# A change to a kernel

A Trainium2 kernel in raw Bass. Each change is traced through the code before it is run; then its result is given, and at the end why.

## The inputs

The reference program's inputs, by name, type and shape:

~~~text
x: float32 [8, 256, 256]
ctx_768: float32 [8, 120, 192]
L0_attn_filt: float32 [512]
L0_xattn_Wq: float32 [256, 1024]
L0_xattn_Wk: float32 [192, 1024]
L0_xattn_Wv: float32 [192, 1024]
L0_xattn_Wo: float32 [1024, 256]
L0_xattn_bo: float32 [256]
L0_xattn_q_down: float32 [256, 32]
L0_xattn_q_up: float32 [32, 1024]
L0_xattn_q_alpha: float32 [1]
L0_xattn_k_down: float32 [192, 32]
L0_xattn_k_up: float32 [32, 1024]
L0_xattn_k_alpha: float32 [1]
L0_xattn_v_down: float32 [192, 32]
L0_xattn_v_up: float32 [32, 1024]
L0_xattn_v_alpha: float32 [1]
L0_xattn_o_down: float32 [1024, 32]
L0_xattn_o_up: float32 [32, 256]
L0_xattn_o_alpha: float32 [1]
L0_xattn_Wk_ipa: float32 [192, 1024]
L0_xattn_Wv_ipa: float32 [192, 1024]
L0_ffn_router_w: float32 [256, 8]
L0_ffn_router_b: float32 [8]
L0_ffn_W1: float32 [8, 256, 128]
L0_ffn_b1: float32 [8, 128]
L0_ffn_W2: float32 [8, 128, 256]
L0_ffn_b2: float32 [8, 256]
L1_attn_norm_w: float32 [256]
L1_attn_skip_w: float32 [512, 256]
L1_attn_in_w: float32 [512, 256]
L1_attn_conv_w: float32 [512, 4]
L1_attn_conv_b: float32 [512]
L1_attn_wd1: float32 [64, 512]
L1_attn_wd2: float32 [512, 64]
L1_attn_wd2_b: float32 [512]
L1_attn_wb: float32 [16, 512]
L1_attn_wc: float32 [16, 512]
L1_attn_A_log: float32 [512, 16]
L1_attn_W_D: float32 [512]
L1_attn_out_w: float32 [256, 512]
L1_xattn_Wq: float32 [256, 256]
L1_xattn_bq: float32 [256]
L1_xattn_Wk: float32 [192, 256]
L1_xattn_bk: float32 [256]
L1_xattn_Wv: float32 [192, 256]
L1_xattn_bv: float32 [256]
L1_xattn_Wo: float32 [256, 256]
L1_xattn_bo: float32 [256]
L1_ffn_q_node_w: float32 [15, 256]
L1_ffn_q_node_b: float32 [15]
L1_ffn_q_w1: float32 [16, 256, 64]
L1_ffn_q_b1: float32 [16, 64]
L1_ffn_q_w2: float32 [16, 64, 256]
L1_ffn_q_b2: float32 [16, 256]
L1_ffn_k_node_w: float32 [15, 256]
L1_ffn_k_node_b: float32 [15]
L1_ffn_k_w1: float32 [16, 256, 64]
L1_ffn_k_b1: float32 [16, 64]
L1_ffn_k_w2: float32 [16, 64, 256]
L1_ffn_k_b2: float32 [16, 256]
L1_ffn_v_node_w: float32 [15, 256]
L1_ffn_v_node_b: float32 [15]
L1_ffn_v_w1: float32 [16, 256, 64]
L1_ffn_v_b1: float32 [16, 64]
L1_ffn_v_w2: float32 [16, 64, 256]
L1_ffn_v_b2: float32 [16, 256]
~~~

## The kernel

This version passes the check below. Parts that the changes do not touch are left out, as marked.

~~~python
import concourse.bass as bass
from concourse import mybir
from contextlib import ExitStack
NB, T, D = 8, 256, 256
P = 128
NT, ND = T // P, D // P
KEYS, IPA = 120, 4
TEXT = KEYS - IPA
CTX = 192
CH = CTX // 2
RANK = 32
H0, DH0 = 16, 64
M0 = H0 * DH0 // P
H1, DH1 = 16, 16
EXPERTS, EF = 8, 128
DI, NS, DTR, KC = 512, 16, 64, 4
NM = DI // P
# ... lines 18 to 21 left out
COLS = {}
# ... lines 23 to 26 left out
    COLS[_name] = (_at, _at + _n)
    _at += _n
NCOLS = _at
# ... lines 30 to 35 left out
NROWS = _at
class Ring:
    def __init__(self, leading, trailing, banks=4):
        self.order, self.bank, self.use = {}, {}, {}
# ... lines 40 to 60 left out
RING_A = Ring(
# ... lines 62 to 66 left out
RING_B = Ring(
# ... lines 68 to 71 left out
TILES = [(t, g) for t in range(NT) for g in range(4)]
# ... lines 73 to 76 left out
SEGMENTS_A = (["conv", "x1", "x1T"] + four("q") + grid("S")[:5] + ["norm0"] + grid("S")[5:]
              + ["PT0", "norm1", "O0", "PT1", "O1", "y1a", "y1", "x2", "x2T", "router", "h0", "gates", "h1", "h2", "h3", "gelu", "maskT"]
              + four("mb") + ["y2a", "y2", "x3"])
SEGMENTS_M = (["rms", "xr", "xrT", "u", "skip", "taps0", "taps1", "gate", "low rank", "delta", "dtx"]
              + [s for n in range(NS) for s in ((f"state{n}", f"add{n-1}") if n else ("state0",))] + ["add15", "y", "my", "x4"])
# ... lines 82 to 90 stand in the diff
        na, nb = ours.index(stop_a, a) + 1 - a, theirs.index(stop_b, b) + 1 - b
        for n in range(na + nb):
            if (n + 1) * na // (na + nb) > n * na // (na + nb):
                order.append(ours[a])
                a += 1
            else:
                order.append(theirs[b])
# ... lines 98 to 105 stand in the diff
        for n, half in enumerate(halves):
            while coming[n] == segment:
# ... lines 108 to 125 stand in the diff
    fp32, bf16, u32 = mybir.dt.float32, mybir.dt.bfloat16, mybir.dt.uint32
    ALU, ACT, AX = mybir.AluOpType, mybir.ActivationFunctionType, mybir.AxisListType
# ... lines 128 to 132 left out
    with ctx:
        def sb(name, shape, dt=fp32, stack=ctx):
            return stack.enter_context(nc.sbuf_tensor(name, shape, dt))
        def sem(name):
            return ctx.enter_context(nc.semaphore(name))
# ... lines 138 to 149 left out
        Cols = sb("Cols", [P, NCOLS]); Rows = sb("Rows", [P, NROWS])
        Aneg = sb("Aneg", [P, NM, NS]); half = sb("half", [P, 4]); lora = sb("lora", [P, 4])
        xin = sb("xin", [P, NT, D])
        def col(name, n):
            a = COLS[name][0] + n
            return Cols[:, a:a + 1]
        def row(name):
            return Rows[:, ROWS[name][0]:ROWS[name][1]]
# ... lines 158 to 177 stand in the diff
        if True:
            r = sb("r", [P, NT, D], stack=st)
            x1 = sb("x1", [P, NT, D], stack=st); x1b = sb("x1b", [P, NT, D], stack=st)
            x1T = sb("x1T", [P, ND, T], stack=st)
            qT = sb("qT", [P, M0, T], stack=st)
# ... lines 183 to 204 left out
        if True:
            rB = sb("rB", [P, NT, D], stack=st)
# ... lines 207 to 209 left out
            bnB = sb("bnB", [P, NT, 6], stack=st); mvB = sb("mvB", [P, NT, 2], stack=st)
            var_B = sb("var_B", [P, NT], stack=st); rstd_B = sb("rstd_B", [P, NT], stack=st)
# ... lines 212 to 217 stand in the diff
                dt_ = sb("dt_", [P, NM, T], stack=mm); dtx = sb("dtx", [P, NM, T], stack=mm)
                hs = sb("hs", [P, 3, NM, T], stack=mm)
                acc = sb("acc", [P, NM, T], stack=mm)
                gate = sb("gate", [P, NM, T], stack=mm)
                bcr, dbc = hs[0:64, 0, 0], hs[0:DTR, 2, 0]
                sp = hs[:, 1]
# ... lines 224 to 231 left out
                P3 = sb("P3", [P, NT, T], stack=mm); P3T = sb("P3T", [P, NT, T], stack=mm)
# ... lines 233 to 235 left out
        setup_full = sem("setup_full"); setup_act = sem("setup_act"); setup_dve = sem("setup_dve")
        setup_pool = sem("setup_pool"); setup_init = sem("setup_init")
        slot_stored = [sem(f"slot_stored{s}") for s in range(SLOTS)]
        v2_stored = [sem(f"v2_stored{s}") for s in range(2)]
# ... lines 240 to 253 left out
        sq_done = sem("sq_done"); xr_ready = sem("xr_ready"); conv_ready = sem("conv_ready")
        xs_ready = sem("xs_ready"); dbc_ready = sem("dbc_ready"); bc_hi = sem("bc_hi"); bc3_ready = sem("bc3_ready")
        dt_act = sem("dt_act"); dt_ready = sem("dt_ready"); dA_ready = sem("dA_ready")
# ... lines 257 to 263 stand in the diff
        def bB(name):
            return psB[:, RING_B.bank[name], :]
# ... lines 266 to 290 left out
        def stored_by(n, s):
            return sum(16 * (NB if name[0] == "vi" else 1) for name in STAGED[:n]
                       if name[0] != "v2" and SLOT[name] % SLOTS == s)
        @block.sync
        def _(sp):
            def load_x(b):
                src = x[bass.ts(b, 1)] if not isinstance(b, int) else x[b:b + 1]
                sp.dma_start(xin[:], src.rearrange("o (t p) d -> p (o t) d", p=P)).then_inc(x_loaded, 16)
# ... lines 299 to 314 stand in the diff
            def load_fw2(j):
                sp.dma_start(FW2[:], fw2[j].rearrange("(m p) n -> p m n", p=P)).then_inc(fw2_loaded, 16)
# ... lines 317 to 319 left out
            for s, loads in setup_loads.items():
                for dst, src in loads:
                    sp.dma_start(dst, src).then_inc(setup_loaded[s], 16)
            for dst, src in weights:
                sp.dma_start(dst, src).then_inc(weights_loaded, 16)
# ... lines 325 to 337 stand in the diff
                    sp.dma_start(k0_all[4 * f:4 * f + 4, m * P:(m + 1) * P, :].rearrange("b p j -> p b j"),
                                 Stage[:, s, 0:4 * KEYS].rearrange("p (b j) -> p b j", j=KEYS)).then_inc(slot_stored[s], 16)
                elif name[0] == "v":
                    _, b, f = name
                    sp.dma_start(v0_all[b, 0:TEXT, f * 512:(f + 1) * 512], Stage[0:TEXT, s, :]).then_inc(slot_stored[s], 16)
                elif name[0] == "vi":
                    f = name[1]
                    for b in range(NB):
                        sp.dma_start(v0_all[b, TEXT:KEYS, f * 512:(f + 1) * 512],
                                     Stage[IPA * b:IPA * (b + 1), s, :]).then_inc(slot_stored[s], 16)
                else:
# ... lines 349 to 360 stand in the diff
                load_x(nxt)
            def first_attention(o_taken, nxt):
                sp.wait_ge(free_A[RING_A.bank["O", 1, 1]], o_taken)
                load_kv(nxt)
            def second_attention(o2_taken, nxt):
                sp.wait_ge(free_A[RING_A.bank["o", 1]], o2_taken)
                load_kv2(nxt)
# ... lines 368 to 374 left out
            def o_counts(a):
                return RING_A.turn(("O", 1, 1), a) + 1
            def rest_counts(b):
                return (RING_A.turn(("o", 1), b) + 1, [RING_B.turn(("hid", j, 3), b) + 1 for j in range(3)],
                        [RING_B.turn(("out", j, 0), b) + 1 for j in range(3)])
# ... lines 380 to 404 stand in the diff
            for s in free_A + free_B:
                po.sem_inc(s, 1)
            po.sem_inc(out_stored, 16)
            po.sem_inc(x6_ready, 1)
            po.sem_inc(x3_ready, 1)
# ... lines 410 to 421 stand in the diff
            po.wait_ge(setup_init, 1)
# ... lines 423 to 426 left out
            def pool_A(i):
                yield "conv"
                rsqrt("A", i * 3)
                yield "x1"
                po.wait_ge(x1_ready, i + 1)
                nc.gpsimd.tensor_tensor(x1b[:], x1[:], row("x0_bo").unsqueeze(1).broadcast_to([P, NT, D]), ALU.add)\
                    .then_inc(x1b_ready, 1)
                for t in range(NT):
                    yield f"norm{t}"
                    po.wait_ge(den_ready, i * NT + (t + 1))
                    nc.gpsimd.tensor_tensor(Pr[:, t, :, 0:TEXT], Pr[:, t, :, 0:TEXT],
                                            rden[:, t, 0, :].unsqueeze(2).broadcast_to([P, H0, TEXT]), ALU.mult)
                    nc.gpsimd.tensor_tensor(Pr[:, t, :, TEXT:KEYS], Pr[:, t, :, TEXT:KEYS],
                                            rden[:, t, 1, :].unsqueeze(2).broadcast_to([P, H0, IPA]), ALU.mult)\
                        .then_inc(probs_ready, 1)
                yield "y1"
                rsqrt("A", i * 3 + 1)
                yield "y2"
                rsqrt("A", i * 3 + 2)
# ... lines 446 to 451 stand in the diff
                        po.wait_ge(acc_ready, i + 1)
                    po.wait_ge(free_B[RING_B.bank["bc", n]], RING_B.turn(("bc", n), i) + 1)
# ... lines 454 to 460 stand in the diff
                yield "my"
                rsqrt("M", i * 2 + 1)
            def pool_X(i):
                yield "x4T"
                po.wait_ge(x4_ready, i + 1)
                nc.gpsimd.tensor_tensor(x4b[:], x4[:], row("x1_bo").unsqueeze(1).broadcast_to([P, NT, D]), ALU.add)\
                    .then_inc(x4b_ready, 1)
                yield "y3"
                rsqrt("X", i)
            def pool_F(i):
                yield "y4"
# ... lines 472 to 482 stand in the diff
            act.wait_ge(setup_loaded["lora"], 16 * len(setup_loads["lora"]))
# ... lines 484 to 494 stand in the diff
                if name[0] == "ki":
                    nc.scalar.activation(Kip[:], ps[:, 0:M0 * NB * IPA].rearrange("p (m b j) -> p m b j", m=M0, b=NB),
                                         ACT.Copy).then_inc(setup_act, 1)
                    act.wait_ge(setup_act, 1)
                elif name[0] == "k":
                    _, m, f = name
# ... lines 501 to 504 left out
                elif name[0] == "v":
                    nc.scalar.activation(Stage[0:KEYS, s, :], ps[0:KEYS, :], ACT.Copy).then_inc(setup_act, 1)
                elif name[0] == "vi":
                    nc.scalar.activation(Stage[0:NB * IPA, s, :], ps[0:NB * IPA, :], ACT.Copy).then_inc(setup_act, 1)
# ... lines 509 to 514 stand in the diff
                act.wait_ge(full_A, RING_A.filled(name, i))
            def take_B(name, i):
                act.wait_ge(full_B, RING_B.filled(name, i))
            def act_A(i):
# ... lines 519 to 559 left out
            def act_M(i):
                c = 0
                def link(ins):
                    nonlocal c
                    c += 1
                    ins.then_inc(links_act_M, 1)
                    act.wait_ge(links_act_M, i * LINKS_ACT_M + c)
# ... lines 567 to 585 left out
                for g in range(2):
# ... lines 587 to 596 stand in the diff
                act.wait_ge(bc_hi, i + 1)
                nc.scalar.activation(dbc, bB("dbc")[0:DTR, 0:T], ACT.Copy).then_inc(dbc_ready, 1)
# ... lines 599 to 620 left out
            def act_X(i):
# ... lines 622 to 647 left out
                nc.scalar.activation(o2T[:].rearrange("p k t -> p (k t)"), bA("oT"), ACT.Copy)\
# ... lines 649 to 654 stand in the diff
                yield "selT"
# ... lines 656 to 671 left out
                for t in range(NT):
                    last = nc.scalar.activation(P3[:, t], bB("S3")[:, t * T:(t + 1) * T], ACT.Exp, bias=nm3[:, t:t + 1],
                                                scale=D ** -0.5, accum_out=den3[:, t:t + 1])
                last.then_inc(free_B[RING_B.bank["S3"]], 1)
                yield "P3"
# ... lines 677 to 688 stand in the diff
            vec = nc.vector
            dve.wait_ge(setup_loaded["lora"], 16 * len(setup_loads["lora"]))
            vec.tensor_scalar(lora[:], Cols[:, COLS["alpha"][0]:COLS["alpha"][1]], 1.0 / RANK, None, ALU.mult)\
# ... lines 692 to 701 stand in the diff
                    dve.wait_ge(setup_loaded[s], 16 * len(setup_loads[s]))
                elif name == ("mq", 0, 0):
                    dve.wait_ge(weights_loaded, 16 * N_WEIGHTS)
                if kind == "v2":
                    if f == 0:
                        dve.wait_ge(setup_pool, 2)
                    if f >= 2:
                        dve.wait_ge(v2_stored[f % 2], 16 * (f // 2))
# ... lines 710 to 716 stand in the diff
                else:
# ... lines 718 to 723 stand in the diff
            dve.wait_ge(a_exp, 1)
            vec.tensor_scalar(Aneg[:], Aneg[:], -1.0, None, ALU.mult).then_inc(setup_vec, 1)
            dve.wait_ge(setup_init, 1)
            def tools(part, i):
                if part in "AX":
                    full, free, ring, rows_, bns, mvs, variance, rstd = full_A, free_A, RING_A, r, bn, mv, var_A, rstd_A
# ... lines 730 to 732 left out
                def link(ins):
                    nonlocal c
                    c += 1
                    ins.then_inc(links_vec[part], 1)
                    dve.wait_ge(links_vec[part], i * LINKS_VEC[part] + c)
                def take(name):
                    dve.wait_ge(full, ring.filled(name, i))
                def give(ins, name):
                    ins.then_inc(free[ring.bank[name]], 1)
# ... lines 742 to 758 left out
                return link, lambda: c, take, give, given, statistics, scale
            def dve_A(i):
# ... lines 761 to 766 stand in the diff
                given("conv")
# ... lines 768 to 775 left out
                for t, g in TILES:
                    if (t, g) == (1, 1):
                        yield "norm0"
                        normalisers(0)
                    yield f"S{t}{g}"
                    take(("S", t, g))
                    hs4 = slice(4 * g, 4 * g + 4)
                    s4 = bA(("S", t, g))[:, 0:4 * KEYS].rearrange("p (h j) -> p h j", j=KEYS)
                    vec.tensor_reduce(mx[:, t, 0, hs4], s4[:, :, 0:TEXT], AX.X, ALU.max)
                    link(vec.tensor_reduce(mx[:, t, 1, hs4], s4[:, :, TEXT:KEYS], AX.X, ALU.max))
                    vec.tensor_tensor(Pr[:, t, hs4, 0:TEXT], s4[:, :, 0:TEXT],
                                      mx[:, t, 0, hs4].unsqueeze(2).broadcast_to([P, 4, TEXT]), ALU.subtract)
# ... lines 788 to 795 left out
                give(vec.tensor_tensor(r[:].rearrange("p t d -> p (t d)"), bA("y1"),
                                       x1b[:].rearrange("p t d -> p (t d)"), ALU.add), "y1")
# ... lines 798 to 853 left out
            def dve_M(i):
# ... lines 855 to 890 left out
                vec.scalar_tensor_tensor(dt_[:].rearrange("p m t -> p (m t)"), dt_[:].rearrange("p m t -> p (m t)"), 0.0,
# ... lines 892 to 911 stand in the diff
                vec.tensor_tensor(yT, acc[:], gate[:], ALU.mult).then_inc(yT_ready, 1)
# ... lines 913 to 923 left out
            def dve_X(i):
                link, linked, take, give, given, statistics, scale = tools("X", i)
                for t, g in TILES:
                    yield f"T{t}{g}"
                    take(("S2", t, g))
                    hs4 = slice(4 * g, 4 * g + 4)
                    s4 = bA(("S2", t, g))[:, 0:4 * KEYS].rearrange("p (h j) -> p h j", j=KEYS)
                    link(vec.tensor_reduce(mx2[:, t, hs4], s4, AX.X, ALU.max))
                    give(vec.tensor_tensor(Pr2[:, t, hs4], s4, mx2[:, t, hs4].unsqueeze(2).broadcast_to([P, 4, KEYS]),
                                           ALU.subtract), ("S2", t, g))
                for t in range(NT):
                    yield f"o{t}"
                    take(("o", t))
                    o = bA(("o", t))[:, 0:H1 * (DH1 + 1)].rearrange("p (h d) -> p h d", d=DH1 + 1)
                    link(vec.reciprocal(rd2[:, t], o[:, :, DH1]))
                    give(vec.tensor_tensor(o2[:, t], o[:, :, 0:DH1], rd2[:, t].unsqueeze(2).broadcast_to([P, H1, DH1]),
                                           ALU.mult), ("o", t))
                yield "y3"
                take("y3")
                dve.wait_ge(x4b_ready, i + 1)
                give(vec.tensor_tensor(r[:].rearrange("p t d -> p (t d)"), bA("y3"),
                                       x4b[:].rearrange("p t d -> p (t d)"), ALU.add), "y3")
# ... lines 946 to 951 stand in the diff
                link, linked, take, give, given, statistics, scale = tools("F", i)
# ... lines 953 to 983 left out
                vec.tensor_scalar(nm3[:], mx3[:], -(D ** -0.5), None, ALU.mult).then_inc(mx3_ready, 1)
                yield "P3"
# ... lines 986 to 994 stand in the diff
                statistics()
# ... lines 996 to 1020 stand in the diff
                    pe.wait_ge(weights_loaded, 16 * N_WEIGHTS)
# ... lines 1022 to 1059 left out
                else:
                    b = name[1]
                    for c in range(2):
# ... lines 1063 to 1070 stand in the diff
                def room(name):
                    pe.wait_ge(free[ring.bank[name]], ring.turn(name, i))
                def taken(name):
                    pe.wait_ge(free[ring.bank[name]], ring.turn(name, i) + 1)
                def full(ins):
                    ins.then_inc(fulls, 1)
# ... lines 1077 to 1084 left out
            def pe_A(i):
# ... lines 1086 to 1095 left out
                for g in range(4):
# ... lines 1097 to 1100 left out
                    for m in (2 * g, 2 * g + 1):
                        for k in range(ND):
                            last = mm(bA(("q", g))[:, (m % 2) * T:(m % 2 + 1) * T], Wq[:, k, m * P:(m + 1) * P],
                                      x1T[:, k], start=k == 0, stop=k == 1)
                    full(last)
                for t, g in TILES:
                    yield f"S{t}{g}"
                    if t == g == 0:
                        pe.wait_ge(kv_loaded, i * 16 * LOADS[0] + 16 * LOADS[0])
# ... lines 1110 to 1118 stand in the diff
                    pe.wait_ge(probs_ready, i * NT + (t + 1))
                    for g in range(4):
                        room(("PT", t, g))
# ... lines 1122 to 1239 left out
            def pe_X(i):
# ... lines 1241 to 1247 left out
                for m in range(ND):
                    for k in range(ND):
                        last = mm(bA("q2")[:, m * T:(m + 1) * T], Wq2[:, k, m * P:(m + 1) * P], x4T[:, k],
                                  start=k == 0, stop=k == 1)
                full(last)
                for t, g in TILES:
                    yield f"T{t}{g}"
                    if t == g == 0:
# ... lines 1256 to 1264 stand in the diff
                    for g in range(4):
                        room(("PT2", t, g))
# ... lines 1267 to 1292 left out
            def pe_F(i):
# ... lines 1294 to 1365 left out
                for t in range(NT):
                    for k in range(NT):
# ... lines 1368 to 1379 stand in the diff
    import ml_dtypes
# ... lines 1381 to 1444 left out
~~~

## The check

Each version is built for the chip and then run in the instruction-level simulator with its race detector on. The run must end, and the outputs must be finite and agree with the reference within bounds. A version can fail by a data race, a semaphore race, a deadlock, NaN or inf, wrong values, a read of memory that it has not written, or a refusal by the build. The simulator fills memory that was never written with NaN and refuses most reads of bytes that still belong to an earlier tile.

## Change 1, to the kernel above

~~~diff
--- before.py
+++ after.py
@@ -82,9 +82,11 @@
 SEGMENTS_X = ["x4T", "qx"] + grid("T") + ["QT0", "o0", "QT1", "o1", "oT", "y3", "x5"]
 SEGMENTS_F = (["x5T", "node", "tree", "selT"]
               + [s for j in range(3) for s in four(f"net{j}") + [f"out{j}a", f"out{j}"]] + ["S3", "P3", "y4", "x6"])
-PAIRS = [("y3", "dtx"), ("x5", "state2"), ("q3", "y"), ("norm0", "x4"), ("x3", "x6")]
+PAIRS = [("x4T", "x5T"), ("T13", "net10"), ("x5", "out1"), ("norm0", "x6"), ("O1", "state4"), ("x2T", "state7"), ("x3", "x4")]
+OPENING_PAIRS = [("conv", "late3"), ("y1", "late25")]
 FIRST_PAIRS = [("q0", "dtx"), ("y2", "state15"), ("x3", "x4")]
-LAST_PAIRS = [("y3", "dtx"), ("x5", "x4"), ("y3", "y4")]
+SECOND_PAIRS = [("x5", "dtx"), ("q3", "state3"), ("x3", "x4")]
+LAST_PAIRS = [("x5", "P3")]
 def interleaved(ours, theirs, pairs):
     order, a, b = [], 0, 0
     for stop_a, stop_b in pairs:
@@ -98,8 +100,9 @@
                 b += 1
     return order + theirs[b:] + ours[a:]
 FIRST = interleaved(SEGMENTS_A, SEGMENTS_M, FIRST_PAIRS)
-STEADY = interleaved(SEGMENTS_X + SEGMENTS_A, SEGMENTS_M + SEGMENTS_F, PAIRS)
-LAST = interleaved(SEGMENTS_X, SEGMENTS_M, LAST_PAIRS[:2]), interleaved(SEGMENTS_X, SEGMENTS_F, LAST_PAIRS[2:])
+SECOND = interleaved(SEGMENTS_X + SEGMENTS_A, SEGMENTS_M, SECOND_PAIRS)
+STEADY = interleaved(SEGMENTS_X + SEGMENTS_A, SEGMENTS_F + SEGMENTS_M, PAIRS)
+LAST = interleaved(SEGMENTS_X, SEGMENTS_F, LAST_PAIRS)
 def write_out(order, *halves):
     coming = [next(half, None) for half in halves]
     for segment in order:
@@ -108,18 +111,23 @@
                 coming[n] = next(half, None)
     assert not any(coming), coming
 MERGES = [("mk", c, f) for c in range(2) for f in range(2)] + [("mv", c, f) for c in range(2) for f in range(2)]
-KV = ([("ki",)] + [("k", m, f) for m in range(M0) for f in range(2)] + [("v", b, f) for b in range(NB) for f in range(2)]
-      + [("vi", f) for f in range(2)] + [("k2", m, f) for m in range(ND) for f in range(2)])
-SETUP = (MERGES + KV + [("v2", b) for b in range(NB)] + [("mq", k, f) for k in range(ND) for f in range(2)]
-         + [("mo", g) for g in range(4)])
-BY_ACT = {name: n for n, name in enumerate(KV)}
+EARLY = (MERGES + [("ki",)] + [("k", m, f) for m in range(M0) for f in range(2)] + [("v", 0, f) for f in range(2)]
+         + [("vi", f) for f in range(2)] + [("mq", k, f) for k in range(ND) for f in range(2)] + [("mo", g) for g in range(4)])
+LATE = ([("v", b, f) for b in range(1, NB) for f in range(2)] + [("k2", m, f) for m in range(ND) for f in range(2)]
+        + [("v2", b) for b in range(NB)])
+SETUP = EARLY + LATE
+BANK = {name: n % 8 for n, name in enumerate(EARLY)} | {name: 4 + n % 4 for n, name in enumerate(LATE)}
+BY_ACT = {name: n for n, name in enumerate([x for x in SETUP if x[0] in ("ki", "k", "v", "vi", "k2")])}
 BY_DVE = {name: n for n, name in enumerate([x for x in SETUP if x not in BY_ACT])}
-STAGED = KV[1:] + [("v2", b) for b in range(NB)]
+EARLY_ACT, EARLY_DVE = len([x for x in EARLY if x in BY_ACT]), len([x for x in EARLY if x in BY_DVE])
+STAGED = [x for x in SETUP if x[0] in ("k", "v", "vi", "k2", "v2")]
 SLOT = {name: n for n, name in enumerate(STAGED)}
+EARLY_STAGED = len([x for x in STAGED if x in EARLY])
 SLOTS = 4
+OPENING = interleaved(SEGMENTS_A, [f"late{n}" for n in range(len(LATE))], OPENING_PAIRS)
 LINKS_VEC = {"A": 26, "M": 26, "X": 12, "F": 11}
 LINKS_ACT_M = 2
-LOADS = (3, 9)
+LOADS = (2, 9)
 def decoder(nc, x, toep, ctxT, ctxiT, cols, rows, ident_in, sel24_in, sel96_in, sel48_in,
             wq, wk, wv, wo, qdT, kdT, vdT, odT, qu, ku, vu, ou, wki, wvi,
             rw, w1, w2, b2, win, wsk, wdbc, wd2, wout, wq2, wk2, wv2, wo2, nw, fw1, fw2, fb2, out):
@@ -158,20 +166,18 @@
         psA = ctx.enter_context(nc.psum_tensor("psA", [P, 4, 512], fp32))
         psB = ctx.enter_context(nc.psum_tensor("psB", [P, 4, 512], fp32))
         with ExitStack() as st:
-            Wk = sb("Wk", [CH, 2, 1024], stack=st); Wv = sb("Wv", [CH, 2, 1024], stack=st)
+            Wk = sb("Wk", [CH, 2, 1024], stack=st)
             Wki = sb("Wki", [CH, 2, 1024], stack=st); Wvi = sb("Wvi", [CH, 2, 1024], stack=st)
-            Wk2 = sb("Wk2", [CH, 2, D], stack=st); Wv2 = sb("Wv2", [CH, 2, D], stack=st)
-            Ct = sb("Ct", [CH, 2, NB * KEYS], stack=st); Ci = sb("Ci", [CH, 2, NB * IPA], stack=st)
+            Ci = sb("Ci", [CH, 2, NB * IPA], stack=st)
             Up = sb("Up", [RANK, 3, 1024], stack=st); Ou = sb("Ou", [RANK, D], stack=st)
             Dn = sb("Dn", [RANK, 1024 + D + 2 * CTX], stack=st)
-            Stage = sb("Stage", [P, SLOTS, 512], stack=st)
-            V2s = sb("V2s", [KEYS, 2, H1, DH1 + 1], stack=st)
             Kip = sb("Kip", [P, M0, NB, IPA], stack=st)
         DnO, DnQ, DnK, DnV = 0, 1024, 1024 + D, 1024 + D + CTX
         x3 = sb("x3", [P, NT, D])
         x5 = sb("x5", [P, NT, D])
-        Kbd = sb("Kbd", [P, M0, 2 * KEYS]); V = sb("V", [KEYS, 1024])
-        Kbd2 = sb("Kbd2", [P, ND, 8, KEYS]); V2 = sb("V2", [KEYS, H1, DH1 + 1])
+        x5r = sb("x5r", [P, NT, D])
+        K = sb("K", [P, M0, KEYS]); V = sb("V", [KEYS, 1024])
+        Kbd2 = sb("Kbd2", [P, ND, 2, KEYS]); V2 = sb("V2", [KEYS, H1, DH1 + 1])
         Uin = sb("Uin", [P, NM, KC - 1 + T])
         dA = sb("dA", [P, 2, NM, T])
         st = ctx
@@ -212,6 +218,11 @@
             ssq = sb("ssq", [P, NT], stack=st)
             x4 = sb("x4", [P, NT, D], stack=st)
             x6 = rB
+            with ExitStack() as late:
+                Wv = sb("Wv", [CH, 2, 1024], stack=late); Ct = sb("Ct", [CH, 2, NB * KEYS], stack=late)
+                Wk2 = sb("Wk2", [CH, 2, D], stack=late); Wv2 = sb("Wv2", [CH, 2, D], stack=late)
+                Stage = sb("Stage", [P, SLOTS, 512], stack=late)
+                V2s = sb("V2s", [KEYS, 2, H1, DH1 + 1], stack=late)
             with ExitStack() as mm:
                 xs = sb("xs", [P, NM, T], stack=mm)
                 bc3 = sb("bc3", [96, T], bf16, stack=mm)
@@ -257,7 +268,7 @@
         scan_done = sem("scan_done"); added = sem("added"); acc_ready = sem("acc_ready"); yT_ready = sem("yT_ready")
         x4_ready = sem("x4_ready"); x4b_ready = sem("x4b_ready"); exp2_done = sem("exp2_done")
         alone_vec = sem("alone_vec"); alone_pe = sem("alone_pe")
-        x5_ready = sem("x5_ready"); sel_ready = sem("sel_ready"); selT_ready = sem("selT_ready")
+        x5_ready = sem("x5_ready"); x5r_ready = sem("x5r_ready"); sel_ready = sem("sel_ready"); selT_ready = sem("selT_ready")
         mx3_ready = sem("mx3_ready"); x6_ready = sem("x6_ready")
         def bA(name):
             return psA[:, RING_A.bank[name], :]
@@ -299,16 +310,14 @@
             def load_kv(b):
                 k = k0_all[bass.ts(b, 1)] if not isinstance(b, int) else k0_all[b:b + 1]
                 v = v0_all[bass.ts(b, 1)] if not isinstance(b, int) else v0_all[b:b + 1]
-                for e in range(2):
-                    sp.dma_start(Kbd[64 * e:64 * e + 64, :, e * KEYS:(e + 1) * KEYS],
-                                 k.rearrange("o (m e p) j -> e p (o m) j", e=2, p=64)[e]).then_inc(kv_loaded, 16)
+                sp.dma_start(K[:], k.rearrange("o (m p) j -> p (o m) j", p=P)).then_inc(kv_loaded, 16)
                 sp.dma_start(V[:], v.rearrange("o j n -> j (o n)")).then_inc(kv_loaded, 16)
             def load_kv2(b):
                 k = k2_all[bass.ts(b, 1)] if not isinstance(b, int) else k2_all[b:b + 1]
                 v = v2_all[bass.ts(b, 1)] if not isinstance(b, int) else v2_all[b:b + 1]
                 kk = k.rearrange("o (m h p) j -> h p (o m) j", h=8, p=DH1)
                 for h in range(8):
-                    sp.dma_start(Kbd2[DH1 * h:DH1 * (h + 1), :, h, :], kk[h]).then_inc(kv2_loaded, 16)
+                    sp.dma_start(Kbd2[DH1 * h:DH1 * (h + 1), :, h % 2, :], kk[h]).then_inc(kv2_loaded, 16)
                 sp.dma_start(V2[:].rearrange("j h d -> j (h d)"), v.rearrange("o j n -> j (o n)")).then_inc(kv2_loaded, 16)
             def load_fw1(j):
                 sp.dma_start(FW1[:], fw1[j].rearrange("(k p) n -> p k n", p=P)).then_inc(fw1_loaded, 16)
@@ -325,13 +334,13 @@
             load_x(0)
             load_fw1(0)
             load_fw2(0)
-            for name in STAGED:
+            def store_piece(name):
                 s = SLOT[name] % SLOTS
                 if name[0] == "v2":
                     b = name[1]
                     sp.wait_ge(setup_dve, BY_DVE[name] + 1)
                     sp.dma_start(v2_all[b], V2s[:, b % 2].rearrange("j h d -> j (h d)")).then_inc(v2_stored[b % 2], 16)
-                    continue
+                    return
                 sp.wait_ge(setup_act, BY_ACT[name] + 1)
                 if name[0] == "k":
                     _, m, f = name
@@ -349,12 +358,20 @@
                     _, m, f = name
                     sp.dma_start(k2_all[4 * f:4 * f + 4, m * P:(m + 1) * P, :].rearrange("b p j -> p b j"),
                                  Stage[:, s, 0:4 * KEYS].rearrange("p (b j) -> p b j", j=KEYS)).then_inc(slot_stored[s], 16)
+            for name in STAGED[:EARLY_STAGED]:
+                store_piece(name)
+            for s in range(SLOTS):
+                sp.wait_ge(slot_stored[s], stored_by(EARLY_STAGED, s))
+            sp.wait_ge(setup_init, 1)
+            load_kv(0)
+            for name in STAGED[EARLY_STAGED:]:
+                store_piece(name)
             for s in range(SLOTS):
                 sp.wait_ge(slot_stored[s], stored_by(len(SLOT), s))
             for s in range(2):
                 sp.wait_ge(v2_stored[s], 16 * NB // 2)
-            sp.wait_ge(setup_init, 1)
-            load_kv(0)
+            sp.wait_ge(setup_act, len(BY_ACT))
+            sp.wait_ge(setup_dve, len(BY_DVE))
             load_kv2(0)
             def first_half(x1_there, nxt):
                 sp.wait_ge(x1_ready, x1_there)
@@ -380,25 +397,26 @@
             for a in range(2):
                 first_half(a + 1, a + 1)
                 first_attention(o_counts(a), a + 1)
-            with sp.Fori(0, NB - 3) as b:
-                nxt_b, nxt_a, x1_there, done = sp.snap(b + 1), sp.snap(b + 3), sp.snap(b + 3), sp.snap(b + 2)
-                o_taken = sp.snap(o_counts(b + 2))
-                o2_taken, hid_taken, out_taken = rest_counts(b)
-                o2_taken = sp.snap(o2_taken)
-                hid_taken, out_taken = [sp.snap(v) for v in hid_taken], [sp.snap(v) for v in out_taken]
-                second_attention(o2_taken, nxt_b)
-                first_half(x1_there, nxt_a)
+            second_attention(rest_counts(0)[0], 1)
+            first_half(3, 3)
+            first_attention(o_counts(2), 3)
+            with sp.Fori(0, NB - 4) as b:
+                nxt_b, nxt_a, x1_there, done = sp.snap(b + 2), sp.snap(b + 4), sp.snap(b + 4), sp.snap(b + 2)
+                o_taken, o2_taken = sp.snap(o_counts(b + 3)), sp.snap(rest_counts(b + 1)[0])
+                hid_taken, out_taken = [[sp.snap(v) for v in vs] for vs in rest_counts(b)[1:]]
                 nets(hid_taken, out_taken, True)
                 sp.wait_ge(x6_ready, done)
                 store(b)
+                second_attention(o2_taken, nxt_b)
+                first_half(x1_there, nxt_a)
                 first_attention(o_taken, nxt_a)
-            for b in range(NB - 3, NB):
-                o2_taken, hid_taken, out_taken = rest_counts(b)
-                if b < NB - 1:
-                    second_attention(o2_taken, b + 1)
+            for b in range(NB - 4, NB):
+                _, hid_taken, out_taken = rest_counts(b)
                 nets(hid_taken, out_taken, b < NB - 1)
                 sp.wait_ge(x6_ready, b + 2)
                 store(b)
+                if b < NB - 2:
+                    second_attention(rest_counts(b + 1)[0], b + 2)
             sp.wait_ge(out_stored, 16 * NB + 16)
         @block.gpsimd
         def _(po):
@@ -410,12 +428,8 @@
             nc.gpsimd.memset(half[:], -0.5).then_inc(setup_pool, 1)
             po.wait_ge(setup_pool, 1)
             nc.gpsimd.memset(V2s[:], 1.0).then_inc(setup_pool, 1)
-            for s in range(2):
-                po.wait_ge(v2_stored[s], 16 * NB // 2)
-            for s in range(SLOTS):
-                po.wait_ge(slot_stored[s], stored_by(len(SLOT), s))
-            po.wait_ge(setup_dve, len(BY_DVE))
-            nc.gpsimd.memset(Kbd[:], 0.0)
+            po.wait_ge(setup_act, EARLY_ACT)
+            po.wait_ge(setup_dve, EARLY_DVE)
             nc.gpsimd.memset(Kbd2[:], 0.0)
             nc.gpsimd.memset(dA[:], 0.0)
             nc.gpsimd.memset(Uin[:], 0.0).then_inc(setup_init, 1)
@@ -446,6 +460,10 @@
             def pool_M(i):
                 yield "rms"
                 rsqrt("M", i * 2)
+                yield "low rank"
+                po.wait_ge(xs_ready, i * 2 + 2)
+                wd = Cols[:, COLS["W_D"][0]:COLS["W_D"][1]].unsqueeze(2).broadcast_to([P, NM, T])
+                nc.gpsimd.tensor_tensor(acc[:], xs[:], wd, ALU.mult).then_inc(acc_ready, 1)
                 for n in range(NS):
                     yield f"add{n}"
                     if n == 0:
@@ -454,7 +472,7 @@
                     for h in range(2):
                         if n:
                             po.wait_ge(added, i * 2 * NS + (2 * n + h - 1))
-                        if h and n + 1 < NS:
+                        if h == 0 and n + 1 < NS:
                             po.wait_ge(scan_done, i * NS + (n + 2))
                         a2 = acc[:, 2 * h:2 * h + 2]
                         nc.gpsimd.tensor_tensor(a2, a2, hs[:, n % 3, 2 * h:2 * h + 2], ALU.add).then_inc(added, 1)
@@ -472,11 +490,13 @@
                 rsqrt("F", i)
             po.wait_ge(setup_loaded["second"], 16 * len(setup_loads["second"]))
             write_out(SEGMENTS_A, pool_A(0))
+            po.wait_ge(kv2_loaded, 16 * LOADS[1])
             write_out(FIRST, pool_A(1), pool_M(0))
-            with po.Fori(0, NB - 2) as i:
-                write_out(STEADY, pool_X(i), pool_A(i + 2), pool_M(i + 1), pool_F(i))
-            write_out(LAST[0], pool_X(NB - 2), pool_M(NB - 1))
-            write_out(LAST[1], pool_X(NB - 1), pool_F(NB - 2))
+            write_out(SECOND, pool_X(0), pool_A(2), pool_M(1))
+            with po.Fori(0, NB - 3) as i:
+                write_out(STEADY, pool_X(i + 1), pool_A(i + 3), pool_F(i), pool_M(i + 2))
+            write_out(LAST + SEGMENTS_M, pool_X(NB - 2), pool_F(NB - 3), pool_M(NB - 1))
+            write_out(LAST, pool_X(NB - 1), pool_F(NB - 2))
             write_out(SEGMENTS_F, pool_F(NB - 1))
         @block.scalar
         def _(act):
@@ -484,11 +504,9 @@
             a0, a1 = COLS["A_log"]
             nc.scalar.activation(Aneg[:], Cols[:, a0:a1].rearrange("p (m n) -> p m n", n=NS), ACT.Exp)\
                 .then_inc(a_exp, 1)
-            for name in KV:
-                n = BY_ACT[name]
+            def take_out(name):
                 s = SLOT.get(name, 0) % SLOTS
-                bank = SETUP.index(name) % 8
-                ps = (psA if bank < 4 else psB)[:, bank % 4, :]
+                ps = (psA if BANK[name] < 4 else psB)[:, BANK[name] % 4, :]
                 act.wait_ge(setup_full, SETUP.index(name) + 1)
                 if SLOT.get(name, 0) >= SLOTS:
                     act.wait_ge(slot_stored[s], stored_by(SLOT[name], s))
@@ -509,6 +527,14 @@
                 else:
                     nc.scalar.activation(Stage[:, s, 0:480], ps[:, 0:480], ACT.Identity,
                                          bias=col("x_bk", name[1])).then_inc(setup_act, 1)
+            def late():
+                for n, name in enumerate(LATE):
+                    if name in BY_ACT:
+                        yield f"late{n}"
+                        take_out(name)
+            for name in BY_ACT:
+                if name in EARLY:
+                    take_out(name)
             act.wait_ge(setup_init, 1)
             act.wait_ge(setup_vec, 1)
             def take_A(name, i):
@@ -587,10 +613,6 @@
                     take_B(("skip", g), i)
                     nc.scalar.activation(gate[:, 2 * g:2 * g + 2, :].rearrange("p m t -> p (m t)"), bB(("skip", g)),
                                          ACT.Silu).then_inc(free_B[RING_B.bank["skip", g]], 1)
-                act.wait_ge(xs_ready, i * 2 + 2)
-                for m in range(NM):
-                    last = nc.scalar.activation(acc[:, m], xs[:, m], ACT.Copy, scale=col("W_D", m))
-                last.then_inc(acc_ready, 1)
                 yield "low rank"
                 take_B("dbc", i)
                 nc.scalar.activation(bc3[0:32], bB("dbc")[64:96, 0:T], ACT.Copy).then_inc(bc_hi, 1)
@@ -649,6 +671,10 @@
                     .then_inc(free_A[RING_A.bank["oT"]], 1)
             def act_F(i):
                 yield "x5T"
+                act.wait_ge(x5_ready, i + 1)
+                if not isinstance(i, int) or i > 0:
+                    act.wait_ge(x6_ready, i + 1)
+                nc.scalar.activation(x5r[:], x5[:], ACT.Copy).then_inc(x5r_ready, 1)
                 take_B("x5T", i)
                 nc.scalar.activation(x5T[:].rearrange("p k t -> p (k t)"), bB("x5T"), ACT.Copy)\
                     .then_inc(free_B[RING_B.bank["x5T"]], 1)
@@ -677,12 +703,14 @@
                 take_B("P3T", i)
                 nc.scalar.activation(P3T[:].rearrange("p k t -> p (k t)"), bB("P3T"), ACT.Copy)\
                     .then_inc(free_B[RING_B.bank["P3T"]], 1)
-            write_out(SEGMENTS_A, act_A(0))
+            write_out(OPENING, act_A(0), late())
+            act.wait_ge(kv2_loaded, 16 * LOADS[1])
             write_out(FIRST, act_A(1), act_M(0))
-            with act.Fori(0, NB - 2) as i:
-                write_out(STEADY, act_X(i), act_A(i + 2), act_M(i + 1), act_F(i))
-            write_out(LAST[0], act_X(NB - 2), act_M(NB - 1))
-            write_out(LAST[1], act_X(NB - 1), act_F(NB - 2))
+            write_out(SECOND, act_X(0), act_A(2), act_M(1))
+            with act.Fori(0, NB - 3) as i:
+                write_out(STEADY, act_X(i + 1), act_A(i + 3), act_F(i), act_M(i + 2))
+            write_out(LAST + SEGMENTS_M, act_X(NB - 2), act_F(NB - 3), act_M(NB - 1))
+            write_out(LAST, act_X(NB - 1), act_F(NB - 2))
             write_out(SEGMENTS_F, act_F(NB - 1))
         @block.vector
         def _(dve):
@@ -692,10 +720,9 @@
                 .then_inc(setup_vec, 1)
             dve.wait_ge(setup_vec, 1)
             merged = {"mq": (0, Wq), "mk": (1, Wk), "mv": (2, Wv), "mo": (3, Wo)}
-            for name in BY_DVE:
-                at = SETUP.index(name)
-                ps = (psA if at % 8 < 4 else psB)[:, at % 4, :]
-                dve.wait_ge(setup_full, at + 1)
+            def take_out(name):
+                ps = (psA if BANK[name] < 4 else psB)[:, BANK[name] % 4, :]
+                dve.wait_ge(setup_full, SETUP.index(name) + 1)
                 kind, f = name[0], name[-1]
                 if name in (("mk", 0, 0), ("mv", 0, 0), ("v2", 0)):
                     s = {"mk": "keys", "mv": "values", "v2": "second"}[kind]
@@ -710,7 +737,7 @@
                     vec.tensor_tensor(V2s[:, f % 2, :, 0:DH1], ps[0:KEYS, 0:D].rearrange("j (h d) -> j h d", d=DH1),
                                       row("x1_bv")[0:KEYS].rearrange("j (h d) -> j h d", d=DH1), ALU.add)\
                         .then_inc(setup_dve, 1)
-                    continue
+                    return
                 n, W = merged[kind]
                 if kind == "mo":
                     w = W[:, 2 * f:2 * f + 2, :].rearrange("p m n -> p (m n)")
@@ -718,6 +745,14 @@
                     w = W[:, name[1], f * 512:(f + 1) * 512]
                 h = CH if kind in ("mk", "mv") else P
                 vec.scalar_tensor_tensor(w, ps[0:h], lora[0:h, n:n + 1], w, ALU.mult, ALU.add).then_inc(setup_dve, 1)
+            def late():
+                for n, name in enumerate(LATE):
+                    if name in BY_DVE:
+                        yield f"late{n}"
+                        take_out(name)
+            for name in BY_DVE:
+                if name in EARLY:
+                    take_out(name)
             for W in (Win, Wsk):
                 for k in range(ND):
                     vec.tensor_scalar(W[:, k], W[:, k], col("norm_w", k), None, ALU.mult)
@@ -761,6 +796,8 @@
                 link, linked, take, give, given, statistics, scale = tools("A", i)
                 yield "conv"
                 dve.wait_ge(x3_ready, i + 1)
+                if not isinstance(i, int) or i > 1:
+                    dve.wait_ge(x5_ready, i - 1)
                 take("conv")
                 give(vec.tensor_tensor(r[:].rearrange("p t d -> p (t d)"), bA("conv"),
                                        xin[:].rearrange("p t d -> p (t d)"), ALU.add), "conv")
@@ -892,20 +929,25 @@
                                          sp[:].rearrange("p m t -> p (m t)"), ALU.max, ALU.add).then_inc(dt_ready, 1)
                 dve.wait_ge(dt_ready, i + 1)
                 link(vec.tensor_tensor(dtx[:], dt_[:], xs[:], ALU.mult))
+                def bc(n):
+                    return bB(("bc", n)).rearrange("p (s t) -> p s t", s=2)
+                def states_input(n):
+                    take(("bc", n))
+                    if n >= 3:
+                        dve.wait_ge(added, i * 2 * NS + 2 * (n - 2))
+                    link(vec.tensor_tensor(hs[:, n % 3], dtx[:], bc(n)[:, 0:1, :].broadcast_to([P, NM, T]), ALU.mult))
+                states_input(0)
                 for n in range(NS):
                     yield f"state{n}"
                     h = hs[:, n % 3]
-                    take(("bc", n))
-                    bc = bB(("bc", n)).rearrange("p (s t) -> p s t", s=2)
-                    if n >= 3:
-                        dve.wait_ge(added, i * 2 * NS + 2 * (n - 2))
-                    link(vec.tensor_tensor(h, dtx[:], bc[:, 0:1, :].broadcast_to([P, NM, T]), ALU.mult))
                     dve.wait_ge(dA_ready, i * NS + (n + 1))
                     h1 = h.rearrange("p m t -> p (m t)")
                     vec.tensor_tensor_scan(h1, dA[:, n % 2].rearrange("p m t -> p (m t)"), h1, 0.0, ALU.mult, ALU.add)\
                         .then_inc(scan_done, 1)
+                    if n + 1 < NS:
+                        states_input(n + 1)
                     dve.wait_ge(scan_done, i * NS + (n + 1))
-                    give(vec.tensor_tensor(h, h, bc[:, 1:2, :].broadcast_to([P, NM, T]), ALU.mult), ("bc", n))
+                    give(vec.tensor_tensor(h, h, bc(n)[:, 1:2, :].broadcast_to([P, NM, T]), ALU.mult), ("bc", n))
                 yield "y"
                 dve.wait_ge(free_B[RING_B.bank["skip", 1]], RING_B.turn(("skip", 1), i) + 1)
                 dve.wait_ge(added, (i + 1) * 2 * NS)
@@ -946,6 +988,8 @@
                 given("y3")
                 statistics()
                 yield "x5"
+                if not isinstance(i, int) or i > 0:
+                    dve.wait_ge(x5r_ready, i)
                 scale(i + 1, x5, x5_ready)
                 assert linked() == LINKS_VEC["X"], linked()
             def dve_F(i):
@@ -986,9 +1030,10 @@
                 given("S3")
                 link(vec.reciprocal(rd3[:], den3[:]))
                 yield "y4"
+                dve.wait_ge(x5r_ready, i + 1)
                 take("y4")
                 for t in range(NT):
-                    last = vec.scalar_tensor_tensor(rB[:, t], bB("y4")[:, t * D:(t + 1) * D], rd3[:, t:t + 1], x5[:, t],
+                    last = vec.scalar_tensor_tensor(rB[:, t], bB("y4")[:, t * D:(t + 1) * D], rd3[:, t:t + 1], x5r[:, t],
                                                     ALU.mult, ALU.add)
                 give(last, "y4")
                 given("y4")
@@ -996,25 +1041,27 @@
                 yield "x6"
                 scale(i + 1, x6, x6_ready)
                 assert linked() == LINKS_VEC["F"], linked()
-            write_out(SEGMENTS_A, dve_A(0))
+            write_out(OPENING, dve_A(0), late())
+            dve.wait_ge(kv2_loaded, 16 * LOADS[1])
             write_out(FIRST, dve_A(1), dve_M(0))
-            with dve.Fori(0, NB - 2) as i:
-                write_out(STEADY, dve_X(i), dve_A(i + 2), dve_M(i + 1), dve_F(i))
-            write_out(LAST[0], dve_X(NB - 2), dve_M(NB - 1))
-            write_out(LAST[1], dve_X(NB - 1), dve_F(NB - 2))
+            write_out(SECOND, dve_X(0), dve_A(2), dve_M(1))
+            with dve.Fori(0, NB - 3) as i:
+                write_out(STEADY, dve_X(i + 1), dve_A(i + 3), dve_F(i), dve_M(i + 2))
+            write_out(LAST + SEGMENTS_M, dve_X(NB - 2), dve_F(NB - 3), dve_M(NB - 1))
+            write_out(LAST, dve_X(NB - 1), dve_F(NB - 2))
             write_out(SEGMENTS_F, dve_F(NB - 1))
         @block.tensor
         def _(pe):
             mm, tp = nc.tensor.matmul, nc.tensor.transpose
             first_of = {("mk", 0, 0): "lora", ("ki",): "keys", ("v", 0, 0): "values", ("k2", 0, 0): "second"}
-            for at, name in enumerate(SETUP):
-                ps = (psA if at % 8 < 4 else psB)[:, at % 4, :]
-                if at >= 8:
-                    before = SETUP[at - 8]
-                    if before in BY_ACT:
-                        pe.wait_ge(setup_act, BY_ACT[before] + 1)
+            def put(name):
+                ps = (psA if BANK[name] < 4 else psB)[:, BANK[name] % 4, :]
+                before = [x for x in SETUP[:SETUP.index(name)] if BANK[x] == BANK[name]]
+                if before:
+                    if before[-1] in BY_ACT:
+                        pe.wait_ge(setup_act, BY_ACT[before[-1]] + 1)
                     else:
-                        pe.wait_ge(setup_dve, BY_DVE[before] + 1)
+                        pe.wait_ge(setup_dve, BY_DVE[before[-1]] + 1)
                 if name in first_of:
                     pe.wait_ge(setup_loaded[first_of[name]], 16 * len(setup_loads[first_of[name]]))
                 elif name == ("mq", 0, 0):
@@ -1063,8 +1110,14 @@
                         last = mm(ps[0:KEYS, 0:D], Ct[:, c, b * KEYS:(b + 1) * KEYS], Wv2[:, c, :],
                                   start=c == 0, stop=c == 1)
                 last.then_inc(setup_full, 1)
-            pe.wait_ge(setup_act, len(BY_ACT))
-            pe.wait_ge(setup_dve, len(BY_DVE))
+            def late():
+                for n, name in enumerate(LATE):
+                    yield f"late{n}"
+                    put(name)
+            for name in EARLY:
+                put(name)
+            pe.wait_ge(setup_act, EARLY_ACT)
+            pe.wait_ge(setup_dve, EARLY_DVE)
             pe.wait_ge(setup_vec, 2)
             def tools(part, i):
                 fulls, free, ring, bank = (full_A, free_A, RING_A, bA) if part in "AX" else (full_B, free_B, RING_B, bB)
@@ -1110,9 +1163,10 @@
                     if t == 0:
                         taken(("q", g))
                     room(("S", t, g))
-                    for m in (2 * g, 2 * g + 1):
-                        last = mm(bA(("S", t, g))[:, (m % 2) * 2 * KEYS:(m % 2 + 1) * 2 * KEYS],
-                                  qT[:, m, t * P:(t + 1) * P], Kbd[:, m], start=True, stop=True)
+                    for h in range(4 * g, 4 * g + 4):
+                        rows_ = slice(DH0 * (h % 2), DH0 * (h % 2 + 1))
+                        last = mm(bA(("S", t, g))[:, (h % 4) * KEYS:(h % 4 + 1) * KEYS],
+                                  qT[rows_, h // 2, t * P:(t + 1) * P], K[rows_, h // 2], start=True, stop=True)
                     full(last)
                 for t in range(NT):
                     yield f"PT{t}"
@@ -1256,9 +1310,12 @@
                         taken("q2")
                         pe.wait_ge(kv2_loaded, i * 16 * LOADS[1] + 16 * LOADS[1])
                     room(("S2", t, g))
-                    full(mm(bA(("S2", t, g))[:, 0:4 * KEYS], q2T[:, g // 2, t * P:(t + 1) * P],
-                            Kbd2[:, g // 2, 4 * (g % 2):4 * (g % 2) + 4].rearrange("p h j -> p (h j)"),
-                            start=True, stop=True))
+                    for half_ in range(2):
+                        first = 64 * (g % 2) + 32 * half_
+                        last = mm(bA(("S2", t, g))[:, 2 * half_ * KEYS:2 * (half_ + 1) * KEYS],
+                                  q2T[first:first + 32, g // 2, t * P:(t + 1) * P],
+                                  Kbd2[first:first + 32, g // 2].rearrange("p h j -> p (h j)"), start=True, stop=True)
+                    full(last)
                 for t in range(NT):
                     yield f"QT{t}"
                     pe.wait_ge(exp2_done, i * NT + (t + 1))
@@ -1368,12 +1425,14 @@
                         last = mm(bB("y4")[:, t * D:(t + 1) * D], P3T[:, k, t * P:(t + 1) * P], v3[:, k],
                                   start=k == 0, stop=k == 1)
                 full(last)
-            write_out(SEGMENTS_A, pe_A(0))
+            write_out(OPENING, pe_A(0), late())
+            pe.wait_ge(kv2_loaded, 16 * LOADS[1])
             write_out(FIRST, pe_A(1), pe_M(0))
-            with pe.Fori(0, NB - 2) as i:
-                write_out(STEADY, pe_X(i), pe_A(i + 2), pe_M(i + 1), pe_F(i))
-            write_out(LAST[0], pe_X(NB - 2), pe_M(NB - 1))
-            write_out(LAST[1], pe_X(NB - 1), pe_F(NB - 2))
+            write_out(SECOND, pe_X(0), pe_A(2), pe_M(1))
+            with pe.Fori(0, NB - 3) as i:
+                write_out(STEADY, pe_X(i + 1), pe_A(i + 3), pe_F(i), pe_M(i + 2))
+            write_out(LAST + SEGMENTS_M, pe_X(NB - 2), pe_F(NB - 3), pe_M(NB - 1))
+            write_out(LAST, pe_X(NB - 1), pe_F(NB - 2))
             write_out(SEGMENTS_F, pe_F(NB - 1))
 def kernel(**inputs):
     import numpy as np
~~~

### Trace

1. Hunks in order.
 - Pair tables, SECOND, OPENING: STEADY's second half becomes SEGMENTS_F + SEGMENTS_M.
 - EARLY/LATE split, BANK, BY_ACT, BY_DVE, STAGED; LOADS becomes (2, 9).
 - Allocation: Wv, Ct, Wk2, Wv2, Stage, V2s move to a `late` stack under `mm`; x5r is new; Kbd becomes K; Kbd2 shrinks to two columns of heads.
 - Semaphore x5r_ready; load_kv, load_kv2 and the SP order.
 - Pool: memsets gated by EARLY counts, acc moved here, scan_done wait at h == 0.
 - ACT: take_out/late, x5r copy, acc removed.
 - DVE: late, conv wait on x5_ready, states_input one state ahead, y4 from x5r.
 - PE: put/late, S matmuls on 64 rows, S2 matmuls on 32 rows.
 - New Fori bounds on every queue.

2. Lists. LATE holds 14 + 4 + 8 = 26 names, late0 to late25, which matches `("y1", "late25")`. All stops of PAIRS rise in F + M (x5T, net10, out1, x6, state4, state7, x4) and in X + A. The index calls succeed.

3. Do the unprinted rings still count correctly? The old psB order was M0, M1 F0, M2 F1, ..., M7 F6, F7. The new one is M0, M1, F0 M2, ..., F4 M6, F5 M7, F6, F7: the same sequence. psA keeps A0, A1, X0 A2, ..., X5 A7, X6, X7. Turns and fills hold.

4. Early overlay. The remaining setup stack is 45,824 bytes per partition. x3 through dA take 29,424 of it, and r, x1 and later ones the rest. Late pieces use Ct, Wv, Wk2, Wv2, Stage and V2s, none of which lies there. Pool waits EARLY_ACT and EARLY_DVE before its memsets and setup_init; ACT and DVE wait setup_init before A(0). SP waits it before load_kv(0). Early readers are finished.

5. Late overlay. Could M(0) write `mm` bytes while Stage is still being stored? SP waits slot_stored for all pieces, both v2_stored, `len(BY_ACT)` and `len(BY_DVE)`, then issues nine kv2 DMAs. Pool, ACT, DVE and PE each wait kv2_loaded >= 144 before FIRST. The Trainium skill's DMA page says only the full increment shows that data has landed, and 144 is the full count. Closed, although lines 224 to 231 are not printed.

6. PSUM in OPENING. LATE uses banks 4 to 7, A(0) uses psA. `put` waits for the last consumer of the same bank; late0 on bank 4 follows that bank's last early name. M(0) is behind kv2_loaded.

7. Slot reuse. `stored_by(SLOT[name], s)` sums exactly the earlier stores of that slot, vi counting 16 * 8. v(0), vi and k stores finish before load_kv(0); later batches load after all stores. SP reaches late stores after setup_init, which needs no late piece, so no cycle forms.

8. SP against engines. Before the loop kv2(1), x(3), kv(3) are issued during SECOND. Loop b = 0: nets(0), x6_ready >= 2, store(0), kv2(2) after X(1), x(4), kv(4) after A(3). STEADY i = 0 needs X(1), A(3), F(0): all loaded. Last b = 3 loads kv2(5), x(7), kv(7); STEADY i = 4 needs exactly those. Tail b = 4 loads kv2(6), b = 5 loads kv2(7), before X(6) and X(7). kv_loaded rises 32 per batch, matching LOADS[0] = 2.

9. x5 and x5r. ACT copies after x5_ready >= i + 1 and, past i = 0, x6_ready >= i + 1; with the initial increment that means F(i-1) has read x5r. DVE overwrites x5 in X(i+1) after x5r_ready >= i + 1. Is PE's x5T transpose still reading x5? The x5T segment precedes y3 on PE, and DVE took y3 first; the Trainium skill states matmuls complete in program order. Closed.

10. x3 and x4. The rule in `interleaved` places ours last in each group, so A's x3 follows M's x4, whose residual it would overwrite. x4 of M(i+2) comes after X(i+1).

11. acc on Pool reads xs after xs_ready i*2+2. The previous acc reader is DVE's y; Pool passed M(i-1)'s "my" rsqrt, downstream of it. Shapes: four W_D columns broadcast over T, all SBUF.

12. hs slots. states_input(n+1) reuses the slot of n-2 and waits added >= 2(n-1): adds 0 to n-2. For n = 0, slot 1 is sp, read before dt_ready. For n = 1, slot 2 held dbc, consumed upstream of dt. Scan n is waited before its multiply.

13. Could the earlier take of ("bc", n+1) block? In FIRST the order is state9, x2, x2T, add8, router, state10. If PE issued bc10 only in state10, DVE in state9 would wait for PE, and PE at x2T for DVE's x2: a cycle. SECOND has state1, x1, add0, x1T, state2 likewise. The PE lines that issue bc are left out (1122 to 1239), so whether they run one state ahead is not shown. This stays open as a possible hang.

14. Pool's `h == 0` wait. add{n} follows state{n+1}; scan n+1 needs adds up to n-2 only. No cycle.

15. S matmuls. Head h uses rows 64*(h%2) of qT and K, column (h%4)*120, ending at 480 of 512. S2 uses rows 64*(g%2) + 32*half_, starts 0, 32, 64, 96; Kbd2 has head h in column h%2, zeros elsewhere from the memset. Values match the block forms. Start=True on a neighbouring column set clears bits, not data.

16. Different row tiles write one bank with no wait between them. The Trainium skill's PSUM page says such writes must be kept apart on silicon. The printed check orders them as one in-order TensorE queue as far as the code shows; whether its detector models row tiles is not stated.

17. Forecast. Two places remain open: the DVE look-ahead on bc (a hang if PE does not run ahead) and the row tiles sharing a bank. Neither is decided by printed lines; the first ranks higher, since it would strike on every schedule. Every traced count, overlay and handoff closes. The riskiest new access, M's first write over Stage and Ct, is closed by `wait_ge(kv2_loaded, 16 * LOADS[1])`. A pass is the likelier outcome.

Verdict before the run: it passes the check (chance of passing: 66 in 100).

### Result

The version failed with a data race.

~~~text
PsumBankConflict: PSUM bank conflict (core 0): PE WRITE(psA) and the earlier PE WRITE(psA) both use PSUM bank 2, partitions 0-31, and nothing orders them: the earlier instruction is PE instruction #122 and engine PE is only synchronized with PE instructions through #101. PSUM collision: two Tensor Engine matmuls from different row tiles (stationary operands at SBUF partitions 0 and 64, tiling mode 64x128) write the same PSUM bank quadrant (partitions 0-127 and 0-127) without ordering. The PE array runs different row tiles of one tiling mode concurrently; on trn2 this is NRT error 1004 (PSUM_COLLISION) at 4 or more fp32 columns per matmul and silently wrong sums at 1-2 columns.
Prior Instruction I-4905 :  PE Matmult wait:S[free_A2]>=2 out=[dt.float32@psA_set+1024:[[2048, 128], [1, 120]]] in=[dt.float32@K_set:[[960, 64], [1, 120]], dt.float32@qT_set:[[2048, 64], [1, 128]]] start_tensor_calc=True stop_tensor_calc=True tile_size=(64, 128) tile_position=(0, 0) 
Current Instruction I-4906 :  PE Matmult out=[dt.float32@psA_set+1144:[[2048, 128], [1, 120]]] in=[dt.float32@K_set+61440:[[960, 64], [1, 120]], dt.float32@qT_set+131072:[[2048, 64], [1, 128]]] start_tensor_calc=True stop_tensor_calc=True tile_size=(64, 128) tile_position=(64, 0) 
~~~

## Trying a fix

Step 16 found it. I-4905 and I-4906 are adjacent heads' score matmuls from row tiles 0 and 64, at psA elements 1024 and 1144, both bank 2. A completion wait must separate row tiles; the 32-row S2 halves need the same.

~~~diff
--- before.py
+++ after.py
@@ -269,4 +269,5 @@
         x4_ready = sem("x4_ready"); x4b_ready = sem("x4b_ready"); exp2_done = sem("exp2_done")
         alone_vec = sem("alone_vec"); alone_pe = sem("alone_pe")
+        rows_S = sem("rows_S"); rows_S2 = sem("rows_S2")
         x5_ready = sem("x5_ready"); x5r_ready = sem("x5r_ready"); sel_ready = sem("sel_ready"); selT_ready = sem("selT_ready")
         mx3_ready = sem("mx3_ready"); x6_ready = sem("x6_ready")
@@ -1164,5 +1165,8 @@
                         taken(("q", g))
                     room(("S", t, g))
-                    for h in range(4 * g, 4 * g + 4):
+                    for h in (4 * g, 4 * g + 2, 4 * g + 1, 4 * g + 3):
+                        if h == 4 * g + 1:
+                            last.then_inc(rows_S, 1)
+                            pe.wait_ge(rows_S, i * len(TILES) + (4 * t + g + 1))
                         rows_ = slice(DH0 * (h % 2), DH0 * (h % 2 + 1))
                         last = mm(bA(("S", t, g))[:, (h % 4) * KEYS:(h % 4 + 1) * KEYS],
@@ -1312,4 +1316,7 @@
                     room(("S2", t, g))
                     for half_ in range(2):
+                        if half_:
+                            last.then_inc(rows_S2, 1)
+                            pe.wait_ge(rows_S2, i * len(TILES) + (4 * t + g + 1))
                         first = 64 * (g % 2) + 32 * half_
                         last = mm(bA(("S2", t, g))[:, 2 * half_ * KEYS:2 * (half_ + 1) * KEYS],
~~~

Even heads now finish before odd heads start, and the first S2 half before the second, so no bank sees two unordered row tiles. Each tile adds one increment, eight per batch, matching `i * len(TILES) + (4 * t + g + 1)`; columns and values stay. Two more semaphores are needed. The run stopped early, so the bc look-ahead of step 13 may still hang, which holds the chance down. Chance of passing: 72 in 100.

The patched version passed the check.

The patch cures the S fault and step 13's hang did not appear in the simulator; it was not run on a chip. The S2 hunk closes the same slip, though no run tested it alone. "A completion wait must separate row tiles" is stricter than the rule: sending each row tile to its own bank would also do. "No bank sees two unordered row tiles" covers left-out PE lines too; for those only the pass speaks.

## Why change 1 failed

The Trainium skill's PSUM page leaves it to software to order different row tiles that write one bank. Before the change each S matmul contracted all 128 rows of `Kbd[:, m]`, and each S2 matmul all 128 of `q2T` and `Kbd2`, so neither loop had row tiles. A run on a chip would meet the fault too: the page measured error 1004 at 4 or more fp32 columns.

The trace in hindsight. Step 16 found the place and left it open. It stated the skill's rule, then let "one in-order TensorE queue as far as the code shows" stand against it. That half of the step was false: by the run's message the PE array runs different row tiles of one tiling mode concurrently, so the in-order queue does not order their writes. The row slices and the shared `bA(("S", t, g))` were printed, and 120 columns is far above 4, so step 17's "Neither is decided by printed lines" was false for the hazard of the row tiles; only the detector's reach was not printed. Step 15 had listed the S and S2 starts and tested only values.

Step 17 then ranked step 13's doubt first and forecast a pass. That doubt rests on left-out PE lines, and the patched version keeps `states_input` and ends without a hang in the simulator. The reason given for the ranking, that the hang "would strike on every schedule", fits the row-tile conflict as well, and that conflict needs no condition on left-out lines.

To carry over. When a matmul is cut into pieces whose operands start at different SBUF partitions, check that no two row tiles of one tiling mode write the same PSUM bank and quadrant without a wait or an explicit drain between them; TensorE queue order does not count as one.
